# A change to a kernel

A Trainium2 kernel in Tile. Each change is traced through the code before it is run; then its result is given, and at the end why.

## The inputs

The reference program's inputs, by name, type and shape:

~~~text
x: float32 [32, 256, 256]
ctx_1024: float32 [32, 256, 256]
mask_1x1xSxS2_ik0: int32 [1, 1, 256, 256]
L0_attn_Wqa: float32 [256, 64]
L0_attn_Wqb: float32 [64, 256]
L0_attn_Wkva: float32 [256, 32]
L0_attn_Wkvb: float32 [32, 128]
L0_attn_Wout: float32 [256, 256]
L0_attn_bout: float32 [256]
L0_xattn_wq: float32 [256, 256]
L0_xattn_bq: float32 [256]
L0_xattn_wk: float32 [256, 256]
L0_xattn_bk: float32 [256]
L0_xattn_wv: float32 [256, 256]
L0_xattn_bv: float32 [256]
L0_xattn_wo: float32 [256, 256]
L0_xattn_bo: float32 [256]
L0_ffn_w1: float32 [1024, 256]
L0_ffn_b1: float32 [1024]
L0_ffn_w2: float32 [256, 1024]
L0_ffn_b2: float32 [256]
~~~

## The kernel

This version passes the check below.

~~~python
from contextlib import ExitStack
import numpy as np
import concourse.bass as bass
import concourse.tile as tile
from concourse import mybir
from concourse.masks import make_identity
from concourse._compat import with_exitstack
F32 = mybir.dt.float32
F32R = mybir.dt.float32r
BF16 = mybir.dt.bfloat16
F16 = mybir.dt.float16
F8 = mybir.dt.float8e4
I32 = mybir.dt.int32
AF = mybir.ActivationFunctionType
ALU = mybir.AluOpType
AX = mybir.AxisListType
PSUM = bass.MemoryType.PSUM
B, S, E = 32, 256, 256
H, KVH, D = 16, 4, 16
QL, KVL, FF = 64, 32, 1024
P = 128
G = 4
HB = 32
TOK = 2 * S
NI = B * S // TOK
NT = TOK // P
EC = E // P
FC = FF // P
SCALE = D ** -0.5
NEG_CAUSAL = -1.0e30
NEG_MASK = -float(2 ** 32)
HIGHEST = 3.0e38
NO_CAP = float(2 ** 100)
EPS = 1e-5
@with_exitstack
def decoder_layer(
    ctx: ExitStack,
    tc: tile.TileContext,
    x, ctxT, mask,
    w_a, w_q, w_k, w_v, w_out, b_out,
    x_wq, x_bq, x_wk, x_bk, x_wv, x_bv, x_wo, x_bo,
    f_w1, f_b1, f_w2, f_b2,
    cossin, ones2, low, sel,
    out,
):
    nc = tc.nc
    const = ctx.enter_context(tc.tile_pool(name="const", bufs=1))
    act = ctx.enter_context(tc.tile_pool(name="act", bufs=2))
    sm = ctx.enter_context(tc.tile_pool(name="sm", bufs=2))
    p_sc = ctx.enter_context(tc.tile_pool(name="p_sc", bufs=3, space=PSUM))
    p_mm = ctx.enter_context(tc.tile_pool(name="p_mm", bufs=2, space=PSUM))
    def mm_bank(name):
        return p_mm.tile([P, 512], F32, tag="mm", name=name)
    def two_banks(name):
        return p_sc.tile([P, 2, 512], F32, tag="sc", name=name)
    def fetch(t, src):
        nc.sync.dma_start(out=t, in_=src)
        return t
    def load(name, src):
        return fetch(const.tile(list(src.shape), src.dtype, name=name), src)
    def load_x(i):
        xt = act.tile([P, NT, E], F32, tag="x", name=f"x_{i}", bufs=5)
        return fetch(xt, x[i * TOK : (i + 1) * TOK, :].rearrange("(t p) e -> p t e", p=P))
    def load_ctx(i):
        ct = act.tile([P, EC, TOK], F32, tag="ctxT", name=f"ctxT_{i}", bufs=1)
        return fetch(ct, ctxT[:, i * TOK : (i + 1) * TOK].rearrange("(c p) t -> p c t", p=P))
    half = const.tile([P, NT], F32, name="half")
    nc.vector.memset(half, -0.5)
    ident = const.tile([P, P], F32, name="ident")
    make_identity(nc, ident)
    first = load_x(0)
    wa_sb = load("wa_sb", w_a)
    bout_sb = load("bout_sb", b_out)
    wk_f = fetch(sm.tile([P, 2, E], F32, tag="hl", name="wk_f"), w_k)
    wq_f = fetch(sm.tile([P, 2, E], F32, tag="hl", name="wq_f"), w_q)
    cs_sb = load("cs_sb", cossin)
    wv_f = fetch(sm.tile([P, KVH * D], F32, tag="ms", name="wv_f"), w_v)
    low_sb = load("low_sb", low)
    ones2_f = fetch(sm.tile([P, P], F32, tag="ms", name="ones2_f"), ones2)
    sel_f = fetch(act.tile([4 * H, 4, P], F32, tag="oT", name="sel_f"), sel)
    wk_s = const.tile([P, 2, E], F32R, name="wk_s")
    wq_s = [const.tile([P, 2, E], F32R, name=f"wq_{h}") for h in "hl"]
    wv_s = const.tile([P, KVH * D], F32R, name="wv_s")
    ones2_sb = const.tile([P, P], F32R, name="ones2_sb")
    sel_sb = const.tile([4 * H, 4, P], F32R, name="sel_sb")
    causal_qk = const.tile([P, 2, S], BF16, name="causal_qk")
    mb_qk = const.tile([P, 2, S], BF16, name="mb_qk")
    cap_kq = const.tile([P, 2, S], F32, name="cap_kq")
    keep = const.tile([P, S], F32, name="keep")
    w2_q = const.tile([P, FC, E], F8, name="w2_q")
    b2_q = const.tile([P, E], F16, name="b2_q")
    def latent_weights():
        nc.scalar.copy(wq_s[0], wq_f)
        nc.gpsimd.tensor_tensor(wq_s[1], wq_f, wq_s[0].bitcast(F32), ALU.subtract)
        for w, f in ((wk_s, wk_f), (wv_s, wv_f)):
            hi = sm.tile(list(f.shape), F32R, tag="t", name="hi_w")
            nc.scalar.copy(hi, f)
            nc.vector.scalar_tensor_tensor(w, hi.bitcast(F32), low_sb, f, ALU.mult, ALU.add)
    def score_constants():
        nc.vector.tensor_copy(ones2_sb, ones2_f)
        nc.gpsimd.tensor_copy(sel_sb, sel_f)
        tri_f = sm.tile([P, 2, S], F32, tag="t", name="tri_f")
        nc.gpsimd.memset(tri_f, 0.0)
        for c in range(2):
            nc.gpsimd.affine_select(
                out=tri_f[:, c, :], in_=tri_f[:, c, :], compare_op=ALU.is_ge, fill=NEG_CAUSAL,
                base=c * P, pattern=[[-1, S]], channel_multiplier=1,
            )
        nc.vector.tensor_copy(causal_qk, tri_f)
    def striped(name, shape, n, column):
        tiles = []
        for i in range(n):
            t = const.tile(shape, F32, name=f"{name}_{i}")
            nc.gpsimd.memset(t, 0.0)
            if column is not None:
                nc.gpsimd.memset(t[:, :, :, column : column + 1], 1.0)
            tiles.append(t)
        return tiles
    maxima = striped("maxima", [P, 2, 4, HB], 3, None)
    v_self = striped("v_self", [P, NT, KVH, HB], 1, 1)[0]
    v_cross = striped("v_cross", [P, NT, H, HB], 1, 1)[0]
    mask_t = act.tile([P, 2, 2, S], F32, tag="xn", name="mask_t")
    mask_sb = mask_t[:, 0].bitcast(I32)
    w2_f = [
        act.tile([P, FC // 2, E], F32, tag=tag, name=f"w2_f{h}", bufs=1)
        for h, tag in enumerate(("hq", "xnF"))
    ]
    b2_f = sm.tile([P, E], F32, tag="y16", name="b2_f")
    later = {}
    for name, src in (
        ("xwk", x_wk), ("xbk", x_bk), ("xwv", x_wv), ("xbv", x_bv), ("wout", w_out),
        ("xwq", x_wq), ("xbq", x_bq), ("xwo", x_wo), ("xbo", x_bo), ("w1", f_w1), ("b1", f_b1),
    ):
        later[name] = (const.tile(list(src.shape), src.dtype, name=f"{name}_sb"), src)
    xwk_sb, xbk_sb, xwv_sb, xbv_sb, wout_sb, xwq_sb, xbq_sb, xwo_sb, xbo_sb, w1_sb, b1_sb = (
        t for t, _ in later.values()
    )
    def fetch_later(*names):
        for n in names:
            fetch(*later[n])
    def fetch_mask():
        fetch(mask_sb, mask.rearrange("(c p) k -> p c k", p=P))
    def fetch_w2(h):
        fetch(w2_f[h], f_w2[:, h * FC // 2 : (h + 1) * FC // 2, :])
        if h == 1:
            fetch(b2_f, f_b2)
    def cross_mask():
        masked = mask_t[:, 1]
        nc.vector.tensor_scalar(masked, mask_sb, 0.0, None, ALU.is_equal)
        allm = sm.tile([P, 2], F32, tag="ve", name="allm")
        nc.vector.tensor_reduce(allm, masked, AX.X, ALU.min)
        keep_c = sm.tile([P, 2], F32, tag="ve", name="keep_c")
        nc.vector.tensor_scalar(keep_c, allm, -1.0, 1.0, ALU.mult, ALU.add)
        keep_t = act.tile([P, 3, P], F32, tag="oT", name="keep_t")
        nc.vector.memset(keep_t[:, 2], 1.0)
        for c in range(2):
            nc.vector.tensor_scalar(
                masked[:, c, :], masked[:, c, :], keep_c[:, c : c + 1], NEG_MASK,
                ALU.mult, ALU.mult,
            )
            nc.vector.tensor_scalar(
                keep_t[:, c], keep_t[:, 2], keep_c[:, c : c + 1], None, ALU.mult
            )
        nc.vector.tensor_copy(mb_qk, masked)
        return masked, keep_t
    def cross_mask_rows(masked):
        ps = mm_bank("ps_mb")
        for kc in range(2):
            for qc in range(2):
                nc.tensor.transpose(
                    ps[:, kc * S + qc * P : kc * S + (qc + 1) * P],
                    masked[:, qc, kc * P : (kc + 1) * P], ident,
                )
        nc.vector.tensor_scalar(
            cap_kq.rearrange("p c q -> p (c q)"), ps, NO_CAP / -NEG_MASK, NO_CAP, ALU.mult, ALU.add
        )
    def kept_rows(keep_t):
        ps = mm_bank("ps_keep")
        for c in range(2):
            nc.tensor.matmul(
                ps[:, c * P : (c + 1) * P], keep_t[:, c], ident, start=True, stop=True
            )
        nc.vector.tensor_copy(keep, ps[:, :S])
    def values_bias():
        rows = act.tile([P, 3, P], F32, tag="oT", name="bias_rows")
        nc.vector.memset(rows[:, 2], 1.0)
        ps = mm_bank("ps_bias")
        for c in range(EC):
            nc.vector.tensor_scalar(rows[:, c], rows[:, 2], xbv_sb[:, c : c + 1], None, ALU.mult)
            nc.tensor.matmul(
                ps[:, :E], rows[:, c], xwo_sb[:, c, :], start=(c == 0), stop=(c == EC - 1)
            )
        nc.vector.tensor_tensor(xbo_sb, ps[:, :E], xbo_sb, ALU.add)
    def quantized(h):
        nc.vector.tensor_copy(
            w2_q[:, h * FC // 2 : (h + 1) * FC // 2, :], w2_f[h], saturate=False
        )
        if h == 1:
            nc.vector.tensor_copy(b2_q, b2_f)
    class Norm:
        def __init__(self, xin, name):
            self.x, self.name = xin, name
            self.stats = sm.tile([P, NT, 6], F32, tag="stats", name=f"stats_{name}")
            self.mv = sm.tile([P, NT, 2], F32, tag="mv", name=f"mv_{name}")
            self.ve = sm.tile([P, NT], F32, tag="ve", name=f"ve_{name}")
            self.rstd = sm.tile([P, NT], F32, tag="rstd", name=f"rstd_{name}")
            self.shift = sm.tile([P, NT], F32, tag="shift", name=f"shift_{name}")
            self.xn = act.tile([P, NT, E], F32, tag="xn", name=f"xn_{name}")
        def moments(self, t2):
            two = slice(2 * t2, 2 * t2 + 2)
            for t in range(2 * t2, 2 * t2 + 2):
                nc.vector.bn_stats(self.stats[:, t, :], self.x[:, t, :])
                nc.vector.bn_aggr(self.mv[:, t, :], self.stats[:, t, :])
            nc.gpsimd.tensor_scalar(self.ve[:, two], self.mv[:, two, 1], EPS, None, ALU.add)
            nc.gpsimd.tensor_tensor(self.rstd[:, two], self.ve[:, two], half[:, two], ALU.pow)
            nc.gpsimd.tensor_scalar(self.ve[:, two], self.mv[:, two, 0], -1.0, None, ALU.mult)
            nc.gpsimd.tensor_tensor(self.shift[:, two], self.ve[:, two], self.rstd[:, two], ALU.mult)
        def scaled(self, t2, row):
            two = slice(2 * t2, 2 * t2 + 2)
            for t in range(2 * t2, 2 * t2 + 2):
                nc.scalar.activation(
                    self.xn[:, t, :], self.x[:, t, :], AF.Identity,
                    bias=self.shift[:, t : t + 1], scale=self.rstd[:, t : t + 1],
                )
            if row is not None:
                nc.gpsimd.tensor_tensor(
                    self.x[:, two, :], self.x[:, two, :],
                    row.unsqueeze(1).to_broadcast([P, 2, E]), ALU.add,
                )
    def transposed(xn, xnT, c, name):
        ps = mm_bank(f"ps_T_{name}_{c}")
        for t in range(NT):
            nc.tensor.transpose(ps[:, t * P : (t + 1) * P], xn[:, t, c * P : (c + 1) * P], ident)
        nc.scalar.copy(xnT[:, c, :], ps)
    def spread(job, t, part, e):
        queue = nc.scalar if job.first and e == 1 else nc.sync
        queue.dma_start(out=t, in_=part[e * 64 : (e + 1) * 64])
    def queries(job, c, hl):
        for e in range(2):
            g = 2 * c + e
            t = act.tile([P, TOK], F32R, tag=f"q{g}{job.set}", name=f"q{g}_{job.name}", bufs=1)
            rows = t.bitcast(F32).rearrange("(r s) t -> s r t", s=2)
            for s in range(2):
                spread(job, rows[s], hl[:, s, :].bitcast(F32), e)
            job.q[g] = t
    def keys(job, c, hl):
        for e in range(2):
            g = 2 * c + e
            t = act.tile([P, 2, TOK], F32R, tag=f"k{g}{job.set}", name=f"k{g}_{job.name}", bufs=1)
            rows = t.bitcast(F32).rearrange("(r s) h t -> s r h t", s=2)
            for s in range(2):
                spread(job, rows[s], hl.bitcast(F32), e)
            job.k[g] = [t[:, h, :] for h in range(2)]
    def halves(name):
        return sm.tile([P, 2, TOK], F32R, tag="hl", name=f"hl_{name}")
    def split(name, r):
        hl = halves(name)
        nc.scalar.copy(hl[:, 0, :], r)
        nc.gpsimd.tensor_tensor(hl[:, 1, :], r, hl[:, 0, :].bitcast(F32), ALU.subtract)
        return hl
    def rope(name, parts, a, b, r):
        ps = mm_bank(f"ps_r_{name}")
        for m in range(2):
            for n, w in enumerate(parts):
                nc.tensor.matmul(
                    ps[:, m * S : (m + 1) * S], w[:, m, :], a[:, b * S : (b + 1) * S],
                    start=(n == 0), stop=(n == len(parts) - 1),
                )
        t = sm.tile([P, 2, S], F32, tag="t", name=f"t_{name}")
        nc.vector.tensor_tensor(t, ps.rearrange("p (m s) -> p m s", m=2), cs_sb, ALU.mult)
        nc.gpsimd.tensor_tensor(r[:, b * S : (b + 1) * S], t[:, 0, :], t[:, 1, :], ALU.add)
    def dense_pair(ps, t2, lhs, w, chunks):
        for t in range(2):
            for c in range(chunks):
                o = (2 * t2 + t) * P
                nc.tensor.matmul(
                    ps[:, t * E : (t + 1) * E], lhs[:, c, o : o + P], w[:, c, :],
                    start=(c == 0), stop=(c == chunks - 1),
                )
    class Job:
        def __init__(self, name, n, causal):
            self.name, self.set, self.causal, self.first = name, n % 2, causal, n == 0
            self.q, self.k = {}, {}
            self.num = {}
            self.mx, self.nmT, self.wT = {}, {}, {}
    units = [(g, b) for g in range(G) for b in range(2)]
    turn = [0]
    def row_max(job, u):
        g, b = units[u]
        mx = maxima[turn[0] % len(maxima)]
        turn[0] += 1
        pts = [two_banks(f"s1_{job.name}_{u}_{hp}") for hp in range(2)]
        for c in range(2):
            w = (c + 1) * P if job.causal else S
            for n, k_ in enumerate(job.k[g]):
                for j in range(4):
                    r = j * HB
                    nc.tensor.matmul(
                        pts[j // 2][:, j % 2, c * S : c * S + w],
                        job.q[g][r : r + HB, b * S + c * P : b * S + (c + 1) * P],
                        k_[r : r + HB, b * S : b * S + w],
                        start=(c == 0 and n == 0), stop=(c == 1 and n == 1),
                    )
        m = sm.tile([P, 2, 4], F32, tag="m", name=f"m_{job.name}_{u}")
        for j in range(4):
            if j == 2:
                catch_up()
            for c in range(2):
                w = (c + 1) * P if job.causal else S
                ms = sm.tile([P, S], F32, tag="ms", name=f"ms_{job.name}_{u}_{j}_{c}")
                nc.vector.tensor_tensor_reduce(
                    ms[:, :w], pts[j // 2][:, j % 2, c * S : c * S + w],
                    (causal_qk if job.causal else mb_qk)[:, c, :w],
                    -1.0, HIGHEST, ALU.add, ALU.min, m[:, c, j : j + 1],
                )
        nc.gpsimd.tensor_copy(mx.bitcast(F32R)[:, :, :, 0], m)
        nc.gpsimd.tensor_tensor(mx[:, :, :, 1], m, mx[:, :, :, 0], ALU.subtract)
        job.mx[u] = mx
    def max_rows(job, u):
        mx = job.mx.pop(u)
        ps = mm_bank(f"ps_max_{job.name}_{u}")
        for c in range(2):
            nc.tensor.transpose(
                ps[:, c * P : (c + 1) * P], mx[:, c].rearrange("p j r -> p (j r)"), ident
            )
        nmT = sm.tile([P, S], F32R, tag="nmT", name=f"nmT_{job.name}_{u}")
        nc.scalar.copy(nmT, ps[:, :S])
        job.nmT[u] = nmT
    waiting = []
    def capped(wT):
        cap = cap_kq.rearrange("p c q -> p (c q)").unsqueeze(1).to_broadcast([P, 2, 2 * S])
        nc.vector.tensor_tensor(wT, wT, cap, ALU.min)
    def catch_up():
        while waiting:
            capped(waiting.pop(0))
    def weigh(job, u):
        g, b = units[u]
        nmT = job.nmT.pop(u)
        pts = [two_banks(f"s2_{job.name}_{u}_{hp}") for hp in range(2)]
        for c in range(2):
            q0 = c * P if job.causal else 0
            kc = slice(b * S + c * P, b * S + (c + 1) * P)
            for n in range(3):
                for j in range(4):
                    r = j * HB
                    nc.tensor.matmul(
                        pts[j // 2][:, j % 2, c * S : c * S + S - q0],
                        job.k[g][n][r : r + HB, kc] if n < 2 else ones2_sb[r : r + HB, :],
                        job.q[g][r : r + HB, b * S + q0 : (b + 1) * S]
                        if n < 2 else nmT[r : r + HB, q0:S],
                        start=(c == 0 and n == 0), stop=(c == 1 and n == 2),
                    )
        job.wT[u] = pts
    def exponential(job, u, hp):
        n = S + P if job.causal else 2 * S
        for pt in [job.wT[u][hp]]:
            wT = sm.tile([P, 2, 2 * S], F32, tag=f"wT{hp}", name=f"wT_{job.name}_{u}_{hp}")
            nc.scalar.activation(wT[:, :, :n], pt[:, :, :n], AF.Exp, scale=SCALE)
            if job.causal:
                for jj in range(2):
                    o = wT[:, jj, :].rearrange("p (c x) -> p c x", c=4)[:, ::2, :]
                    nc.gpsimd.affine_select(
                        out=o, in_=o, compare_op=ALU.is_ge, fill=0.0, base=0,
                        pattern=[[0, 2], [1, P]], channel_multiplier=-1,
                    )
            elif hp == 0:
                capped(wT)
            else:
                waiting.append(wT)
            job.wT[u][hp] = wT
    def values(job, u):
        g, b = units[u]
        av = mm_bank(f"av_{job.name}_{u}")
        wTs = job.wT.pop(u)
        for c in range(2):
            q0 = c * P if job.causal else 0
            for j in range(4):
                head = g if job.causal else 4 * g + j
                nc.tensor.matmul(
                    av[j * HB : (j + 1) * HB, q0:S],
                    job.v[:, 2 * b + c, head, :],
                    wTs[j // 2][:, j % 2, c * S : c * S + S - q0],
                    start=(c == 0), stop=(c == 1),
                )
        if b == 0:
            job.num[g] = sm.tile([P, TOK], F32, tag="num", name=f"num_{job.name}_{g}", bufs=3)
        nc.scalar.copy(job.num[g][:, b * S : (b + 1) * S], av[:, :S])
        if b == 1:
            gather(job, g, job.num.pop(g))
    def gather(job, g, num):
        if g == 0:
            job.oT = act.tile([P, EC, TOK], F32, tag="oT", name=f"oT_{job.name}")
            job.den = sm.tile([2 * H, S], F32, tag="den", name=f"den_{job.name}")
        for b in range(2):
            nc.sync.dma_start(
                out=job.den[b * H + 4 * g : b * H + 4 * g + 4, :],
                in_=num[1::HB, b * S : (b + 1) * S],
            )
        nc.sync.dma_start(
            out=job.oT[g % 2 * 64 : g % 2 * 64 + 64, g // 2, :],
            in_=num.rearrange("(r s) t -> s r t", s=2)[0],
        )
    def invert(job):
        job.rec_f = sm.tile([2 * H, S], F32, tag="rec", name=f"rec_{job.name}", bufs=1)
        nc.vector.reciprocal(job.rec_f, job.den)
    def rounded(job):
        job.rec = sm.tile([4 * H, S], F32R, tag="rechl", name=f"rechl_{job.name}", bufs=1)
        hi = job.rec[: 2 * H]
        nc.scalar.copy(hi, job.rec_f)
        nc.gpsimd.tensor_tensor(job.rec[2 * H :], job.rec_f, hi.bitcast(F32), ALU.subtract)
    def divide(job, c):
        ps = mm_bank(f"ps_d_{job.name}_{c}")
        for b in range(2):
            nc.tensor.matmul(
                ps[:, b * S : (b + 1) * S], sel_sb[:, 2 * c + b, :], job.rec,
                start=True, stop=True,
            )
        nc.vector.tensor_tensor(job.oT[:, c, :], ps, job.oT[:, c, :], ALU.mult)
    jobs, steps = [], []
    order = [("a", 0), ("a", 1)]
    for i in range(NI - 2):
        order += [("x", i), ("a", i + 2)]
    order += [("x", NI - 2), ("x", NI - 1)]
    where = {}
    for n, (kind, i) in enumerate(order):
        job = Job(f"{kind}{i}", n, kind == "a")
        where[kind, i] = (8 * n, job)
        steps += [(job, u) for u in range(8)]
    places = {}
    def at(pos, fn, rank=0):
        places.setdefault(round(2 * pos), []).append((rank, fn))
    def entries(i):
        s0, ja = where["a", i]
        c0, jx = where["x", i]
        st = {}
        tight = i in (0, NI - 1)
        def load():
            st["x"] = first if i == 0 else load_x(i)
        def ln(name, t2, pos, gap):
            def moments():
                if t2 == 0:
                    st["norm"] = Norm(st["x"], f"{name}{i}")
                st["norm"].moments(t2)
            def scaled():
                st["norm"].scaled(t2, {"a": bout_sb, "x": xbo_sb, "f": None}[name])
            at(pos, moments, 1)
            at(pos + gap, scaled, 1)
        def tr(name):
            def run():
                tag = "xnF" if name == "f" else "xnT"
                st["xnT"] = act.tile([P, EC, TOK], F32, tag=tag, name=f"xnT_{name}{i}", bufs=1)
                for c in range(EC):
                    transposed(st["norm"].xn, st["xnT"], c, f"{name}{i}")
            return run
        def lat():
            ps = mm_bank(f"ps_lat_{i}")
            for c in range(EC):
                nc.tensor.matmul(
                    ps[: QL + KVL, :], wa_sb[:, c, :], st["xnT"][:, c, :],
                    start=(c == 0), stop=(c == EC - 1),
                )
            hl = halves(f"lat_{i}")
            n = QL + KVL
            nc.scalar.copy(hl[:n, 0, :], ps[:n])
            nc.vector.tensor_tensor(hl[:n, 1, :], ps[:n], hl[:n, 0, :].bitcast(F32), ALU.subtract)
            hl = hl.bitcast(F32)
            st["lq"] = sm.tile([P, TOK], F32R, tag="lq", name=f"lq_{i}", bufs=1)
            st["lk"] = sm.tile([P, TOK], F32R, tag="lk", name=f"lk_{i}", bufs=1)
            for s in range(4):
                nc.sync.dma_start(
                    out=st["lk"].bitcast(F32)[s * KVL : (s + 1) * KVL], in_=hl[QL:n, s % 2, :]
                )
            for s in range(2):
                nc.sync.dma_start(
                    out=st["lq"].bitcast(F32)[s * QL : (s + 1) * QL], in_=hl[:QL, s, :]
                )
        def rotated(kind, c, pos):
            def run():
                r = st[kind, c] = sm.tile([P, TOK], F32, tag="r", name=f"r{kind}_{i}_{c}")
                parts = [w[:, :, c * P : (c + 1) * P] for w in (wq_s if kind == "q" else [wk_s])]
                for b in range(2):
                    rope(f"{kind}{i}_{c}_{b}", parts, st["l" + kind], b, r)
            def behind():
                (keys if kind == "k" else queries)(ja, c, split(f"{kind}{i}_{c}", st[kind, c]))
            at(pos, run)
            at(pos + 0.5, behind, 1)
        def value():
            ja.v = v_self
            ps = mm_bank(f"ps_v_{i}")
            for t in range(NT):
                nc.tensor.matmul(
                    ps[:, t * KVH * D : (t + 1) * KVH * D],
                    st["lk"][:, t * P : (t + 1) * P], wv_s, start=True, stop=True,
                )
            nc.scalar.copy(
                ja.v[:, :, :, 0::2],
                ps[:, : NT * KVH * D].rearrange("p (t h d) -> p t h d", t=NT, h=KVH),
            )
        def out_proj(job, w, t2):
            def run():
                ps = mm_bank(f"ps_o_{job.name}_{t2}")
                dense_pair(ps, t2, job.oT, w, EC)
                y = st["x"][:, 2 * t2 : 2 * t2 + 2, :].rearrange("p t e -> p (t e)")
                nc.vector.tensor_tensor(y, ps, y, ALU.add)
            return run
        def ctx_in():
            st["ctx"] = load_ctx(i)
        def xkey(c):
            def run():
                ps = mm_bank(f"ps_xk_{i}_{c}")
                for k in range(EC):
                    nc.tensor.matmul(
                        ps, xwk_sb[:, k, c * P : (c + 1) * P], st["ctx"][:, k, :],
                        start=(k == 0), stop=(k == EC - 1),
                    )
                hl = halves(f"xk{i}_{c}")
                b = xbk_sb[:, c : c + 1]
                nc.scalar.activation(hl[:, 0, :], ps, AF.Identity, bias=b)
                nc.vector.scalar_tensor_tensor(
                    hl[:, 1, :], ps, b, hl[:, 0, :].bitcast(F32), ALU.add, ALU.subtract
                )
                keys(jx, c, hl)
            return run
        def xvalue(t2):
            def run():
                jx.v = v_cross
                ps = mm_bank(f"ps_xv_{i}_{t2}")
                dense_pair(ps, t2, st["ctx"], xwv_sb, EC)
                for t in range(2):
                    nc.scalar.copy(
                        jx.v[:, 2 * t2 + t, :, 0::2],
                        ps[:, t * E : (t + 1) * E].rearrange("p (h d) -> p h d", h=H),
                    )
            return run
        def xquery(c, pos):
            def run():
                ps = mm_bank(f"ps_xq_{i}_{c}")
                for k in range(EC):
                    nc.tensor.matmul(
                        ps, xwq_sb[:, k, c * P : (c + 1) * P], st["xnT"][:, k, :],
                        start=(k == 0), stop=(k == EC - 1),
                    )
                r = sm.tile([P, TOK], F32, tag="r", name=f"rx_{i}_{c}")
                nc.vector.scalar_tensor_tensor(
                    r.rearrange("p (b s) -> p b s", b=2),
                    ps.rearrange("p (b s) -> p b s", b=2), xbq_sb[:, c : c + 1],
                    keep.unsqueeze(1).to_broadcast([P, 2, S]), ALU.add, ALU.mult,
                )
                st["x", c] = r
            at(pos, run)
            at(pos + 0.5, lambda: queries(jx, c, split(f"xq{i}_{c}", st["x", c])), 1)
        def hidden(f):
            def run():
                if f == 0:
                    st["hq"] = act.tile([P, FC, TOK], F8, tag="hq", name=f"hq_{i}", bufs=1)
                ps = mm_bank(f"ps_h_{i}_{f}")
                for c in range(EC):
                    nc.tensor.matmul(
                        ps, w1_sb[:, c, f * P : (f + 1) * P], st["xnT"][:, c, :],
                        start=(c == 0), stop=(c == EC - 1),
                    )
                nc.scalar.activation(
                    st["hq"][:, f, :], ps, AF.Relu, bias=b1_sb[:, f : f + 1], saturate=False
                )
            return run
        def final(t2, pos):
            def run():
                ps = mm_bank(f"ps_y_{i}_{t2}")
                dense_pair(ps, t2, st["hq"], w2_q, FC)
                y16 = sm.tile([P, 2, E], F16, tag="y16", name=f"y16_{i}_{t2}")
                nc.vector.tensor_tensor(
                    y16, ps.rearrange("p (t e) -> p t e", t=2),
                    b2_q.unsqueeze(1).to_broadcast([P, 2, E]), ALU.add,
                )
                y = st["x"][:, 2 * t2 : 2 * t2 + 2, :]
                nc.gpsimd.tensor_tensor(y, y, y16, ALU.add)
            def store():
                o = i * TOK + 2 * t2 * P
                nc.sync.dma_start(
                    out=out[o : o + 2 * P, :].rearrange("(t p) e -> p t e", p=P),
                    in_=st["x"][:, 2 * t2 : 2 * t2 + 2, :],
                )
            at(pos, run)
            at(pos + 0.5, store, 1)
        if i == 0:
            p = dict(load=-16, ln=-14, gap=0.5, tr=-12, lat=-11, k0=-9, q0=-8, k1=0.5, q1=1.5, v=2.5)
        elif i == 1:
            p = dict(load=-12, ln=-0.5, gap=1, tr=2, lat=3, k0=4.5, q0=5.5, k1=6.5, q1=7.5, v=10.5)
            p = {k: v if k == "gap" else v - 8 for k, v in p.items()}
        elif i == 2:
            p = dict(load=-16, ln=-14.5, gap=1, tr=-8, lat=-7, k0=-5.5, q0=-4.5, k1=-3.5, q1=-2.5, v=0.5)
        else:
            p = dict(load=-16, ln=-14.5, gap=1, tr=-11, lat=-10, k0=-7.5, q0=-6.5, k1=-5.5, q1=-4.5, v=0.5)
        at(s0 + p["load"], load)
        for t2 in range(2):
            ln("a", t2, s0 + p["ln"] + t2 * p["gap"], p["gap"])
        at(s0 + p["tr"], tr("a"))
        at(s0 + p["lat"], lat)
        for c in range(EC):
            for kind in "kq":
                rotated(kind, c, s0 + p[f"{kind}{c}"])
        at(s0 + p["v"], value)
        if i in (0, NI - 1):
            p = dict(inv=11.5, div=12.5, o=13, gap=0.5, tr=14.5, q0=15, q1=15.5, k0=10.5, k1=11.5)
        else:
            p = dict(inv=12.5, div=13.5, o=14.5, gap=1, tr=17, q0=17.5, q1=19.5, k0=16, k1=19)
        at(s0 + p["inv"], lambda: invert(ja), 1)
        at(s0 + p["inv"] + 0.5, lambda: rounded(ja), 1)
        p.update(
            {NI - 1: dict(ctx=-8.5, v0=2.5, v1=2.5)}.get(i, dict(ctx=-12, v0=-4, v1=-1))
        )
        p.update({
            NI - 2: dict(inv2=11.5, div2=12.5, o2=13.5, gap2=1, tr2=16, h=[16.5 + f / 2 for f in range(FC)], y0=22.5, y1=23),
            NI - 1: dict(inv2=11.5, div2=13, o2=13.5, gap2=0.5, tr2=15.5, h=[16 + f / 2 for f in range(FC)], y0=20, y1=20.5),
        }.get(i, dict(inv2=11.5, div2=12.5, o2=13.5, gap2=1, tr2=16, h=[17, 18, 19, 20, 21, 22, 23, 26], y0=26.5, y1=31.5)))
        at(c0 + p["ctx"], ctx_in)
        at(c0 + p["inv2"], lambda: invert(jx), 1)
        at(c0 + p["inv2"] + 0.5, lambda: rounded(jx), 1)
        for c in range(EC):
            at(s0 + p["div"], lambda c=c: divide(ja, c))
            at(s0 + p["o"] + c * p["gap"], out_proj(ja, wout_sb, c))
            ln("x", c, s0 + p["o"] + c * p["gap"], p["gap"])
            xquery(c, s0 + p[f"q{c}"])
            at(s0 + p[f"k{c}"], xkey(c))
            at(c0 + p[f"v{c}"], xvalue(c))
            at(c0 + p["div2"], lambda c=c: divide(jx, c))
            at(c0 + p["o2"] + c * p["gap2"], out_proj(jx, xwo_sb, c))
            ln("f", c, c0 + p["o2"] + c * p["gap2"], p["gap2"])
            final(c, c0 + p[f"y{c}"])
        at(s0 + p["tr"], tr("x"))
        at(c0 + p["tr2"], tr("f"))
        for f in range(FC):
            at(c0 + p["h"][f], hidden(f))
    for i in range(NI):
        entries(i)
    at(-11.5, latent_weights)
    at(-9.5, score_constants)
    at(-1, fetch_mask)
    at(0.5, lambda: fetch_later("xwk", "xbk", "xwv", "xbv"))
    at(2.5, lambda: fetch_later("wout", "xwq", "xbq", "xwo", "xbo"))
    for h in range(2):
        at(4 + h, lambda h=h: fetch_w2(h))
    at(6, lambda: fetch_later("w1", "b1"))
    found = []
    at(4, lambda: found.extend(cross_mask()))
    at(5, lambda: cross_mask_rows(found[0]))
    at(5.5, lambda: kept_rows(found[1]))
    at(6.5, values_bias)
    for h in range(2):
        at(7.5 + h, lambda h=h: quantized(h))
    ctx.enter_context(tc.manual_schedule(engines={mybir.EngineType.PE, mybir.EngineType.DVE, mybir.EngineType.Activation, mybir.EngineType.Pool, mybir.EngineType.SP}))
    n = len(steps)
    for p in range(min(places), max(places) + 1):
        s, b = p // 2, p % 2
        got = lambda lag: steps[s - lag] if s >= 0 and 0 <= s - lag < n else None
        if b == 0:
            if got(0):
                row_max(*got(0))
            else:
                catch_up()
            if got(1):
                max_rows(*got(1))
        else:
            if got(2):
                weigh(*got(2))
                exponential(*got(2), 0)
            if got(3):
                values(*got(3))
            if got(2):
                exponential(*got(2), 1)
        for _, fn in sorted(places.get(p, []), key=lambda place: place[0]):
            fn()
def _column(b):
    return np.ascontiguousarray(b.reshape(-1, P).T)
def _chunks(w):
    return np.ascontiguousarray(w.reshape(-1, P, w.shape[1]).transpose(1, 0, 2))
def _swap(w):
    return w.reshape(w.shape[0], -1, 2)[:, :, ::-1].reshape(w.shape)
def _both(w):
    return np.ascontiguousarray(np.stack([w, _swap(w)], axis=1))
def _constants():
    inv = (np.float32(1.0) / np.float32(10000.0) ** (np.arange(0, D, 2, dtype=np.float32) / np.float32(D))).astype(np.float32)
    f = np.outer(np.arange(S, dtype=np.float32), inv).astype(np.float32)
    cs = np.zeros((P // D, D, 2, S), np.float32)
    c, s = np.cos(f).T, np.sin(f).T
    cs[:, 0::2, 0], cs[:, 1::2, 0] = c, c
    cs[:, 0::2, 1], cs[:, 1::2, 1] = -s, s
    sel = np.zeros((2, 2, 2, 8, 2, 2, 8, D), np.float32)
    for b in range(2):
        for c in range(2):
            for h in range(8):
                sel[:, b, c, h, c, b, h] = 1.0
    low = np.zeros((P, 1), np.float32)
    low[2 * KVL :] = -1.0
    ones2 = np.zeros((4, HB, P), np.float32)
    ones2[:, :2] = 1.0
    return {"cossin": cs.reshape(P, 2, S), "ones2": ones2.reshape(P, P), "low": low, "sel": sel.reshape(4 * H, 4, P)}
def _layout(a):
    wkvb = a["L0_attn_Wkvb"].reshape(KVL, KVH, D, 2)
    every = lambda b: np.ascontiguousarray(np.broadcast_to(b, (P, b.shape[0])))
    return {
        "x": a["x"].reshape(B * S, E),
        "ctxT": np.ascontiguousarray(a["ctx_1024"].reshape(B * S, E).T),
        "mask": a["mask_1x1xSxS2_ik0"].reshape(S, S),
        "w_a": _chunks(np.concatenate([a["L0_attn_Wqa"], a["L0_attn_Wkva"]], axis=1)),
        "w_q": np.tile(_both(a["L0_attn_Wqb"]), (2, 1, 1)),
        "w_k": np.tile(_both(np.repeat(wkvb[..., 0], H // KVH, axis=1).reshape(KVL, H * D)), (4, 1, 1)),
        "w_v": np.tile(wkvb[..., 1].reshape(KVL, KVH * D), (4, 1)),
        "w_out": _chunks(a["L0_attn_Wout"]),
        "b_out": every(a["L0_attn_bout"]),
        "x_wq": _chunks(a["L0_xattn_wq"].T),
        "x_bq": _column(a["L0_xattn_bq"]),
        "x_wk": _chunks(a["L0_xattn_wk"].T),
        "x_bk": _column(a["L0_xattn_bk"]),
        "x_wv": _chunks(a["L0_xattn_wv"].T),
        "x_bv": _column(a["L0_xattn_bv"]),
        "x_wo": _chunks(a["L0_xattn_wo"].T),
        "x_bo": every(a["L0_xattn_bo"]),
        "f_w1": _chunks(a["L0_ffn_w1"].T),
        "f_b1": np.ascontiguousarray(a["L0_ffn_b1"].reshape(FC, P).T),
        "f_w2": _chunks(a["L0_ffn_w2"].T),
        "f_b2": every(a["L0_ffn_b2"]),
        **_constants(),
    }
def kernel(**inputs):
    import concourse.bacc as _bacc
    from concourse.bass_utils import run_bass_kernel_spmd as _run
    arrays = _layout({k: np.asarray(v) for k, v in inputs.items()})
    nc = _bacc.Bacc("TRN2", target_bir_lowering=False, num_devices=1)
    feeds, args = {}, []
    for name, v in arrays.items():
        v = np.ascontiguousarray(v)
        feeds[f"in_{name}"] = v
        args.append(
            nc.dram_tensor(f"in_{name}", v.shape, mybir.dt.from_np(v.dtype), kind="ExternalInput").ap()
        )
    args.append(nc.dram_tensor("out_y", (B * S, E), F32, kind="ExternalOutput").ap())
    with tile.TileContext(nc) as tc:
        decoder_layer(tc, *args)
    r = _run(nc, [feeds], core_ids=[0])
    return r.results[0]["out_y"].reshape(B, S, E)
~~~

## The check

Each version is built for the chip and then run in the instruction-level simulator with its race detector on. The run must end, and the outputs must be finite and agree with the reference within bounds. A version can fail by a data race, a semaphore race, a deadlock, NaN or inf, wrong values, a read of memory that it has not written, or a refusal by the build. The simulator fills memory that was never written with NaN and refuses most reads of bytes that still belong to an earlier tile. Tile gives a tile its slot at its first write; tiles of one tag take their slots in the order in which the code first writes them, while other ready work may be reordered; a deadlock over slots is found when the kernel is built. The race detector takes semaphore waits and drains, with what follows from them, as order. Queue order serves between TensorE's matmuls and transposes, except in the row-tile case below; on another engine it does not order a compute instruction's write after an earlier compute instruction's read, whatever the distance. It also counts as data races, when nothing orders them, two engines on one PSUM bank and 32-partition quadrant, reads included; two matmuls from different row tiles of one tiling mode into one bank and quadrant; and two Pool instructions in which different Q7 cores both read or both write the same 16 partitions, the cores being counted from each operand's start partition. A wait on an engine's compute instruction covers its earlier compute instructions. Most reads of SBUF or PSUM bytes last written under another tensor's name are refused, padding included.

## Change 1, to the kernel above

~~~diff
--- before.py
+++ after.py
@@ -68,15 +68,16 @@
     nc.vector.memset(half, -0.5)
     ident = const.tile([P, P], F32, name="ident")
     make_identity(nc, ident)
+    mask_t = act.tile([P, 2, 2, S], F32, tag="x", name="mask_t", bufs=5)
     first = load_x(0)
     wa_sb = load("wa_sb", w_a)
     bout_sb = load("bout_sb", b_out)
-    wk_f = fetch(sm.tile([P, 2, E], F32, tag="hl", name="wk_f"), w_k)
-    wq_f = fetch(sm.tile([P, 2, E], F32, tag="hl", name="wq_f"), w_q)
+    wk_f = fetch(sm.tile([P, 2, E], F32, tag="hl", name="wk_f", bufs=3), w_k)
+    wq_f = fetch(sm.tile([P, 2, E], F32, tag="hl", name="wq_f", bufs=3), w_q)
     cs_sb = load("cs_sb", cossin)
-    wv_f = fetch(sm.tile([P, KVH * D], F32, tag="ms", name="wv_f"), w_v)
+    wv_f = fetch(sm.tile([P, KVH * D], F32, tag="ms", name="wv_f", bufs=1), w_v)
     low_sb = load("low_sb", low)
-    ones2_f = fetch(sm.tile([P, P], F32, tag="ms", name="ones2_f"), ones2)
+    ones2_f = fetch(sm.tile([P, P], F32, tag="nmT", name="ones2_f"), ones2)
     sel_f = fetch(act.tile([4 * H, 4, P], F32, tag="oT", name="sel_f"), sel)
     wk_s = const.tile([P, 2, E], F32R, name="wk_s")
     wq_s = [const.tile([P, 2, E], F32R, name=f"wq_{h}") for h in "hl"]
@@ -85,7 +86,7 @@
     sel_sb = const.tile([4 * H, 4, P], F32R, name="sel_sb")
     causal_qk = const.tile([P, 2, S], BF16, name="causal_qk")
     mb_qk = const.tile([P, 2, S], BF16, name="mb_qk")
-    cap_kq = const.tile([P, 2, S], F32, name="cap_kq")
+    cap_kq = const.tile([P, 2, S], BF16, name="cap_kq")
     keep = const.tile([P, S], F32, name="keep")
     w2_q = const.tile([P, FC, E], F8, name="w2_q")
     b2_q = const.tile([P, E], F16, name="b2_q")
@@ -116,16 +117,15 @@
                 nc.gpsimd.memset(t[:, :, :, column : column + 1], 1.0)
             tiles.append(t)
         return tiles
-    maxima = striped("maxima", [P, 2, 4, HB], 3, None)
+    maxima = striped("maxima", [P, 2, 4, HB], 2, None)
     v_self = striped("v_self", [P, NT, KVH, HB], 1, 1)[0]
     v_cross = striped("v_cross", [P, NT, H, HB], 1, 1)[0]
-    mask_t = act.tile([P, 2, 2, S], F32, tag="xn", name="mask_t")
     mask_sb = mask_t[:, 0].bitcast(I32)
     w2_f = [
         act.tile([P, FC // 2, E], F32, tag=tag, name=f"w2_f{h}", bufs=1)
         for h, tag in enumerate(("hq", "xnF"))
     ]
-    b2_f = sm.tile([P, E], F32, tag="y16", name="b2_f")
+    b2_f = sm.tile([P, E], F32, tag="y16", name="b2_f", bufs=1)
     later = {}
     for name, src in (
         ("xwk", x_wk), ("xbk", x_bk), ("xwv", x_wv), ("xbv", x_bv), ("wout", w_out),
@@ -147,9 +147,9 @@
     def cross_mask():
         masked = mask_t[:, 1]
         nc.vector.tensor_scalar(masked, mask_sb, 0.0, None, ALU.is_equal)
-        allm = sm.tile([P, 2], F32, tag="ve", name="allm")
+        allm = const.tile([P, 2], F32, name="allm")
         nc.vector.tensor_reduce(allm, masked, AX.X, ALU.min)
-        keep_c = sm.tile([P, 2], F32, tag="ve", name="keep_c")
+        keep_c = const.tile([P, 2], F32, name="keep_c")
         nc.vector.tensor_scalar(keep_c, allm, -1.0, 1.0, ALU.mult, ALU.add)
         keep_t = act.tile([P, 3, P], F32, tag="oT", name="keep_t")
         nc.vector.memset(keep_t[:, 2], 1.0)
@@ -205,7 +205,7 @@
             self.ve = sm.tile([P, NT], F32, tag="ve", name=f"ve_{name}")
             self.rstd = sm.tile([P, NT], F32, tag="rstd", name=f"rstd_{name}")
             self.shift = sm.tile([P, NT], F32, tag="shift", name=f"shift_{name}")
-            self.xn = act.tile([P, NT, E], F32, tag="xn", name=f"xn_{name}")
+            self.xn = act.tile([P, NT, E], F32, tag="xn", name=f"xn_{name}", bufs=1)
         def moments(self, t2):
             two = slice(2 * t2, 2 * t2 + 2)
             for t in range(2 * t2, 2 * t2 + 2):
@@ -252,7 +252,7 @@
                 spread(job, rows[s], hl.bitcast(F32), e)
             job.k[g] = [t[:, h, :] for h in range(2)]
     def halves(name):
-        return sm.tile([P, 2, TOK], F32R, tag="hl", name=f"hl_{name}")
+        return sm.tile([P, 2, TOK], F32R, tag="hl", name=f"hl_{name}", bufs=3)
     def split(name, r):
         hl = halves(name)
         nc.scalar.copy(hl[:, 0, :], r)
@@ -303,11 +303,9 @@
                     )
         m = sm.tile([P, 2, 4], F32, tag="m", name=f"m_{job.name}_{u}")
         for j in range(4):
-            if j == 2:
-                catch_up()
             for c in range(2):
                 w = (c + 1) * P if job.causal else S
-                ms = sm.tile([P, S], F32, tag="ms", name=f"ms_{job.name}_{u}_{j}_{c}")
+                ms = sm.tile([P, S], F32, tag="ms", name=f"ms_{job.name}_{u}_{j}_{c}", bufs=1)
                 nc.vector.tensor_tensor_reduce(
                     ms[:, :w], pts[j // 2][:, j % 2, c * S : c * S + w],
                     (causal_qk if job.causal else mb_qk)[:, c, :w],
@@ -327,12 +325,11 @@
         nc.scalar.copy(nmT, ps[:, :S])
         job.nmT[u] = nmT
     waiting = []
-    def capped(wT):
+    def catch_up():
         cap = cap_kq.rearrange("p c q -> p (c q)").unsqueeze(1).to_broadcast([P, 2, 2 * S])
-        nc.vector.tensor_tensor(wT, wT, cap, ALU.min)
-    def catch_up():
         while waiting:
-            capped(waiting.pop(0))
+            wT = waiting.pop(0)
+            nc.vector.tensor_tensor(wT, wT, cap, ALU.min)
     def weigh(job, u):
         g, b = units[u]
         nmT = job.nmT.pop(u)
@@ -354,7 +351,7 @@
     def exponential(job, u, hp):
         n = S + P if job.causal else 2 * S
         for pt in [job.wT[u][hp]]:
-            wT = sm.tile([P, 2, 2 * S], F32, tag=f"wT{hp}", name=f"wT_{job.name}_{u}_{hp}")
+            wT = sm.tile([P, 2, 2 * S], F32, tag=f"wT{hp}", name=f"wT_{job.name}_{u}_{hp}", bufs=3)
             nc.scalar.activation(wT[:, :, :n], pt[:, :, :n], AF.Exp, scale=SCALE)
             if job.causal:
                 for jj in range(2):
@@ -363,8 +360,6 @@
                         out=o, in_=o, compare_op=ALU.is_ge, fill=0.0, base=0,
                         pattern=[[0, 2], [1, P]], channel_multiplier=-1,
                     )
-            elif hp == 0:
-                capped(wT)
             else:
                 waiting.append(wT)
             job.wT[u][hp] = wT
@@ -383,14 +378,14 @@
                     start=(c == 0), stop=(c == 1),
                 )
         if b == 0:
-            job.num[g] = sm.tile([P, TOK], F32, tag="num", name=f"num_{job.name}_{g}", bufs=3)
+            job.num[g] = sm.tile([P, TOK], F32, tag="num", name=f"num_{job.name}_{g}")
         nc.scalar.copy(job.num[g][:, b * S : (b + 1) * S], av[:, :S])
         if b == 1:
             gather(job, g, job.num.pop(g))
     def gather(job, g, num):
         if g == 0:
             job.oT = act.tile([P, EC, TOK], F32, tag="oT", name=f"oT_{job.name}")
-            job.den = sm.tile([2 * H, S], F32, tag="den", name=f"den_{job.name}")
+            job.den = sm.tile([2 * H, S], F32, tag="den", name=f"den_{job.name}", bufs=1)
         for b in range(2):
             nc.sync.dma_start(
                 out=job.den[b * H + 4 * g : b * H + 4 * g + 4, :],
@@ -436,7 +431,7 @@
         tight = i in (0, NI - 1)
         def load():
             st["x"] = first if i == 0 else load_x(i)
-        def ln(name, t2, pos, gap):
+        def ln(name, t2, pos, pos2):
             def moments():
                 if t2 == 0:
                     st["norm"] = Norm(st["x"], f"{name}{i}")
@@ -444,7 +439,7 @@
             def scaled():
                 st["norm"].scaled(t2, {"a": bout_sb, "x": xbo_sb, "f": None}[name])
             at(pos, moments, 1)
-            at(pos + gap, scaled, 1)
+            at(pos2, scaled, 1)
         def tr(name):
             def run():
                 tag = "xnF" if name == "f" else "xnT"
@@ -567,7 +562,7 @@
             def run():
                 ps = mm_bank(f"ps_y_{i}_{t2}")
                 dense_pair(ps, t2, st["hq"], w2_q, FC)
-                y16 = sm.tile([P, 2, E], F16, tag="y16", name=f"y16_{i}_{t2}")
+                y16 = sm.tile([P, 2, E], F16, tag="y16", name=f"y16_{i}_{t2}", bufs=1)
                 nc.vector.tensor_tensor(
                     y16, ps.rearrange("p (t e) -> p t e", t=2),
                     b2_q.unsqueeze(1).to_broadcast([P, 2, E]), ALU.add,
@@ -583,50 +578,48 @@
             at(pos, run)
             at(pos + 0.5, store, 1)
         if i == 0:
-            p = dict(load=-16, ln=-14, gap=0.5, tr=-12, lat=-11, k0=-9, q0=-8, k1=0.5, q1=1.5, v=2.5)
+            p = dict(load=-16, m=(-14, -13.5), n=(-13, -12.5), tr=-12, lat=-11, k=(-9, 0.5), q=(-8, 1.5), v=2.5)
         elif i == 1:
-            p = dict(load=-12, ln=-0.5, gap=1, tr=2, lat=3, k0=4.5, q0=5.5, k1=6.5, q1=7.5, v=10.5)
-            p = {k: v if k == "gap" else v - 8 for k, v in p.items()}
-        elif i == 2:
-            p = dict(load=-16, ln=-14.5, gap=1, tr=-8, lat=-7, k0=-5.5, q0=-4.5, k1=-3.5, q1=-2.5, v=0.5)
+            p = dict(load=-20, m=(-8.5, -7.5), n=(-7.5, -6.5), tr=-6, lat=-5, k=(-3.5, -1.5), q=(-2.5, -0.5), v=2.5)
         else:
-            p = dict(load=-16, ln=-14.5, gap=1, tr=-11, lat=-10, k0=-7.5, q0=-6.5, k1=-5.5, q1=-4.5, v=0.5)
+            p = dict(load=-27, m=(-20.5, -18.5), n=(-16.5, -15.5), tr=-14, lat=-13, k=(-11.5, -6.5), q=(-10.5, -5.5), v=1)
         at(s0 + p["load"], load)
-        for t2 in range(2):
-            ln("a", t2, s0 + p["ln"] + t2 * p["gap"], p["gap"])
+        for c in range(2):
+            ln("a", c, s0 + p["m"][c], s0 + p["n"][c])
         at(s0 + p["tr"], tr("a"))
         at(s0 + p["lat"], lat)
         for c in range(EC):
             for kind in "kq":
-                rotated(kind, c, s0 + p[f"{kind}{c}"])
+                rotated(kind, c, s0 + p[kind][c])
         at(s0 + p["v"], value)
         if i in (0, NI - 1):
-            p = dict(inv=11.5, div=12.5, o=13, gap=0.5, tr=14.5, q0=15, q1=15.5, k0=10.5, k1=11.5)
+            p = dict(inv=11.5, div=12.5, o=(13, 13.5), n=(13.5, 14), tr=14.5, q=(-1, -0.5), k=(-5, -4), ctx=-8, v=(3.5, 4))
+            if i == 0:
+                p.update(ctx=-13, v=(-2, 0))
         else:
-            p = dict(inv=12.5, div=13.5, o=14.5, gap=1, tr=17, q0=17.5, q1=19.5, k0=16, k1=19)
+            p = dict(inv=12, div=14.5, o=(15.5, 16.5), n=(18.5, 18.5), tr=20, q=(-3, -1), k=(-8, 1), ctx=-13, v=(-2, 0))
+            if i == NI - 2:
+                p.update(k=(-8, -1.5), v=(-2, -0.5))
+        p.update({
+            NI - 2: dict(inv2=13, div2=14.5, o2=(15.5, 16.5), n2=(16.5, 17.5), tr2=18, h=[18.5 + f / 2 for f in range(FC)], y=(23.5, 24)),
+            NI - 1: dict(inv2=12.5, div2=14, o2=(14.5, 15), n2=(15, 15.5), tr2=16.5, h=[17 + f / 2 for f in range(FC)], y=(21, 21.5)),
+        }.get(i, dict(inv2=13, div2=14.5, o2=(15.5, 16.5), n2=(16.5, 17.5), tr2=18, h=(19, 19.5, 20, 20.5, 21, 21.5, 22, 23), y=(25.5, 26.5))))
         at(s0 + p["inv"], lambda: invert(ja), 1)
         at(s0 + p["inv"] + 0.5, lambda: rounded(ja), 1)
-        p.update(
-            {NI - 1: dict(ctx=-8.5, v0=2.5, v1=2.5)}.get(i, dict(ctx=-12, v0=-4, v1=-1))
-        )
-        p.update({
-            NI - 2: dict(inv2=11.5, div2=12.5, o2=13.5, gap2=1, tr2=16, h=[16.5 + f / 2 for f in range(FC)], y0=22.5, y1=23),
-            NI - 1: dict(inv2=11.5, div2=13, o2=13.5, gap2=0.5, tr2=15.5, h=[16 + f / 2 for f in range(FC)], y0=20, y1=20.5),
-        }.get(i, dict(inv2=11.5, div2=12.5, o2=13.5, gap2=1, tr2=16, h=[17, 18, 19, 20, 21, 22, 23, 26], y0=26.5, y1=31.5)))
         at(c0 + p["ctx"], ctx_in)
         at(c0 + p["inv2"], lambda: invert(jx), 1)
         at(c0 + p["inv2"] + 0.5, lambda: rounded(jx), 1)
         for c in range(EC):
             at(s0 + p["div"], lambda c=c: divide(ja, c))
-            at(s0 + p["o"] + c * p["gap"], out_proj(ja, wout_sb, c))
-            ln("x", c, s0 + p["o"] + c * p["gap"], p["gap"])
-            xquery(c, s0 + p[f"q{c}"])
-            at(s0 + p[f"k{c}"], xkey(c))
-            at(c0 + p[f"v{c}"], xvalue(c))
+            at(s0 + p["o"][c], out_proj(ja, wout_sb, c))
+            ln("x", c, s0 + p["o"][c], s0 + p["n"][c])
+            xquery(c, c0 + p["q"][c])
+            at(c0 + p["k"][c], xkey(c))
+            at(c0 + p["v"][c], xvalue(c))
             at(c0 + p["div2"], lambda c=c: divide(jx, c))
-            at(c0 + p["o2"] + c * p["gap2"], out_proj(jx, xwo_sb, c))
-            ln("f", c, c0 + p["o2"] + c * p["gap2"], p["gap2"])
-            final(c, c0 + p[f"y{c}"])
+            at(c0 + p["o2"][c], out_proj(jx, xwo_sb, c))
+            ln("f", c, c0 + p["o2"][c], c0 + p["n2"][c])
+            final(c, c0 + p["y"][c])
         at(s0 + p["tr"], tr("x"))
         at(c0 + p["tr2"], tr("f"))
         for f in range(FC):
@@ -650,26 +643,31 @@
         at(7.5 + h, lambda h=h: quantized(h))
     ctx.enter_context(tc.manual_schedule(engines={mybir.EngineType.PE, mybir.EngineType.DVE, mybir.EngineType.Activation, mybir.EngineType.Pool, mybir.EngineType.SP}))
     n = len(steps)
+    sums = {}
+    for k, (job, u) in enumerate(steps):
+        sums.setdefault(k + (3 if job.causal else 4), []).append((job, u))
     for p in range(min(places), max(places) + 1):
         s, b = p // 2, p % 2
         got = lambda lag: steps[s - lag] if s >= 0 and 0 <= s - lag < n else None
         if b == 0:
             if got(0):
                 row_max(*got(0))
-            else:
-                catch_up()
             if got(1):
                 max_rows(*got(1))
         else:
             if got(2):
                 weigh(*got(2))
                 exponential(*got(2), 0)
-            if got(3):
-                values(*got(3))
+            for unit in sums.get(s, []):
+                values(*unit)
             if got(2):
                 exponential(*got(2), 1)
-        for _, fn in sorted(places.get(p, []), key=lambda place: place[0]):
-            fn()
+        for rank in range(2):
+            for r, fn in places.get(p, []):
+                if r == rank:
+                    fn()
+            if b == 0 and rank == 0:
+                catch_up()
 def _column(b):
     return np.ascontiguousarray(b.reshape(-1, P).T)
 def _chunks(w):
~~~

### Trace

1. The hunks, in order.
   - `mask_t` moves from tag "xn" to tag "x" (5 slots).
   - "hl" goes to 3 slots and "ms" to 1. `ones2_f` moves to "nmT".
   - `cap_kq` becomes BF16, `maxima` 2 tiles, and "y16" 1 slot.
   - `allm` and `keep_c` move to const. "xn" goes to 1 slot.
   - `catch_up` leaves the middle of `row_max`, and both halves of a cross unit go to `waiting`.
   - "wT0" and "wT1" go to 3 slots, "num" to 2, "den" to 1.
   - The position tables are rewritten, and `ln` takes `pos2`.
   - `values` runs at lag 3 (causal) or 4 (cross) through `sums`. `catch_up` runs after rank 0 of each even half-step.

2. Does SBUF still hold? Bytes per partition:
   - const: 51,968, with 2 `maxima` of 1,024, `cap_kq` 1,024, `v_cross` 8,192, `w1` 8,192 and the two new small tiles 64.
   - act: x 20,480, ctxT 4,096, oT 8,192, xn 4,096, hq 4,096, xnF 4,096, xnT 4,096, q 16,384, k 32,768, in all 98,304.
   - sm: hl 12,288, ms 1,024, nmT 2,048, t 4,096, small statistics 512, num 4,096, den, rec and rechl 3,072, lq and lk 4,096, r 4,096, wT 24,576, y16 1,024, in all 60,928.
   - The sum is 211,200. The Trainium skill's SBUF page gives about 208 KiB usable, 212,992. It fits by about 1,600. PSUM stays at 3·2+2 = 8 banks.

3. Job places. NI = 16. For i ≥ 2, a_i starts at s0 = 16i−8; x_i starts at c0 = 16i+16 up to i = 14, and x15 at 248.

4. Tag "x": does the mask starve a load? First writes: x0 in the set-up (`first = load_x(0)`), x1 at −12, x2 at −3, mask at −1, x3 at 13, x4 at 29. x0 is stored last at 16+27 = 43, so x4 cannot have its slot. The mask's readers are `cross_mask` (4) and `cross_mask_rows` (5), so that slot is free by 29, and allocation is from the pool of free slots. Then x5 loads at 45 after x0's store at 43, x6 at 61 after 59, and x15 at 205 after x10's 203. A strict rotation would lock here; a free pool does not.

5. Tag "wT", 3 slots. Unit k writes at k+2.5; cross units are read at k+4.5. At step s the half hp=0 is written before `values` of unit s−4, so units s−2, s−3 and s−4 fill exactly three slots. Capping: both halves are queued at k+2.5, `catch_up` runs at k+3, and the matmuls read at k+4.5. The last unit, 255, is capped at 258 and read at 259.5; the loop runs past 269. No unit is read uncapped.

6. Two units in one step. At s = 27, `sums` holds x0 u7 (23+4) and a2 u0 (24+3), in that order. "num" then holds x0's g3 and a2's g0: two slots, x0's g2 having been gathered at 25.5. It suffices.

7. "den", 1 slot. a0 is inverted at 11.5 and a1's first gather is 12.5. a1 is inverted at 20 and x0 gathers at 21.5. x0 is inverted at 16+13 = 29, but a2's first gather (u1, k=25) is issued at 28.5, before it. Can that lock? The SP DMA waits for DVE's `reciprocal` on x0's `den`, whose last DMA was issued at 27.5. Before that reciprocal DVE has the rope product of a3 at 28.5 (its `lk` sent at 27), `row_max` of a2 u5 (keys sent at 18), and the x1 query at 29 (xnT from 28). None needs a DMA queued behind the blocked one. Invert of x0 stands first of rank 1. SP merely stalls. Last trip: a15 gathers at 236.5, x13 inverts at 237, with the same shape.

8. Keys, one slot per group and set. a3's `keys` c=0 are issued at 29, while a2's g1 is last read by `weigh` of u3 at 29.5. SP waits on PE. That `weigh` needs `nmT` from ACT and a score bank freed by DVE, neither behind this DMA. c=1 comes at 34, after u7's `weigh` at 33.5. x15 uses set 1: its keys at 243 and 244 follow a15's last `weigh` at 241.5. Order holds.

9. "xn", 1 slot. Middle pattern relative to s0: a is written −16.5 to its transpose at −14; x 18.5 to 20; f 40.5 to 42. Modulo 16 these are 15.5–18, 2.5–4 and 8.5–10, disjoint. Ends: x0 13.5–14.5 against a2 7.5–10; x15 245.5–246.5, f14 256.5–258, f15 263–264.5. Two Norms' statistics overlap at most, and those tags keep 2 slots.

10. Shared inputs.
   - xnT: a1 2–3, a2 10–11, x0 14.5–15.5, a3 26–27, x1 28–31.
   - lk: a2's `lat` at 11 follows a1's `value` at 10.5; afterwards `value` is s0+1 and the next `lat` s0+3.
   - ctxT: x_i's last use is c0+1, the next load c0+3; x14 ends at 239.5 and x15 loads at 240.
   - `v_self`: a1 writes at 10.5 after `values` of a0 u7 in that half-step, and reads from 11.5.
   - `v_cross`: x15 writes at 251.5 after x14's last `values` there and at 252, read from 252.5.
   - oT: x0's first gather at 21.5 takes a0's slot; a2's at 28.5 follows a1's projection at 24.5; x14's at 245.5 follows x13's at 240.5.

11. Smaller places. `cap_kq` holds only 0 and 2^100, both exact in bf16, and VectorE converts on read. The two `maxima` alternate: unit s+2 rewrites one after the transpose at s+1, and Tile adds that wait. `ms` and `y16` at one slot cost waits only. `wv_f` and `ones2_f` are consumed by −9.5, before the first `ms` and `nmT`; each later tile writes what it reads. `b2_f` is read at 8.5, the first `y16` is at 41.5. Every use of a changed tag names the same `bufs`.

12. Late jobs: x14's hidden layer 258.5–262, outputs 264 and 264.5; x15's transpose 264.5, hidden from 265, outputs 269 and 269.5. hq's reader at 264.5 is issued before its next writer at 265.

13. Forecast: a pass. The riskiest accesses are the early `den` gather and x4's load. The first is closed by `at(c0 + p["inv2"], lambda: invert(jx), 1)`, which needs nothing queued behind it; the second by the mask's last read at 5 and allocation from free slots.

Verdict before the run: it passes the check (chance of passing: 82 in 100).

### Result

The version passed the check. It also gave the right result on a Trainium2 chip.

## Why change 1 passed

A near version deadlocked:

~~~text
DeadlockException: Deadlock detected!
Tile xn_a1_268 (needed by I-331, InstActivation from kernel.py::221) is waiting for a slot of tag 'xn' of pool 'act' (bufs=1); all of that tag's slots are held by mask_t_119.
If the tiles on a line above must be live at the same time, raise bufs= for their tag or give some of them another tag.
  line 736, in kernel: with tile.TileContext(nc) as tc:
~~~

From that version to this one:

~~~diff
--- before.py
+++ after.py
@@ -69,4 +69,5 @@
     ident = const.tile([P, P], F32, name="ident")
     make_identity(nc, ident)
+    mask_t = act.tile([P, 2, 2, S], F32, tag="x", name="mask_t", bufs=5)
     first = load_x(0)
     wa_sb = load("wa_sb", w_a)
@@ -120,5 +121,4 @@
     v_self = striped("v_self", [P, NT, KVH, HB], 1, 1)[0]
     v_cross = striped("v_cross", [P, NT, H, HB], 1, 1)[0]
-    mask_t = act.tile([P, 2, 2, S], F32, tag="xn", name="mask_t", bufs=1)
     mask_sb = mask_t[:, 0].bitcast(I32)
     w2_f = [
@@ -148,7 +148,7 @@
         masked = mask_t[:, 1]
         nc.vector.tensor_scalar(masked, mask_sb, 0.0, None, ALU.is_equal)
-        allm = sm.tile([P, 2], F32, tag="ve", name="allm")
+        allm = const.tile([P, 2], F32, name="allm")
         nc.vector.tensor_reduce(allm, masked, AX.X, ALU.min)
-        keep_c = sm.tile([P, 2], F32, tag="ve", name="keep_c")
+        keep_c = const.tile([P, 2], F32, name="keep_c")
         nc.vector.tensor_scalar(keep_c, allm, -1.0, 1.0, ALU.mult, ALU.add)
         keep_t = act.tile([P, 3, P], F32, tag="oT", name="keep_t")
~~~

The easiest break was the single "xn" slot. `mask_t` is filled by `at(-1, fetch_mask)` and last read by the transposes of `cross_mask_rows` at 5. Norm a1, with s0 = 8, first writes `xn` at 0.5, and its transposes run at 2. In the near version both tiles share "xn" with bufs=1, so the ACTIVATE waits for the mask's slot. The mask's last readers stand on the PE queue behind a1's transposes, which need that ACTIVATE. This is the message: `xn_a1_268` waits, slot held by `mask_t_119`.

Here `mask_t = act.tile([P, 2, 2, S], F32, tag="x", name="mask_t", bufs=5)` puts it beside x0, x1, x2 and x3: five tiles, five slots. x4 loads at 29, long after 5. The passing kernel before the change had two "xn" slots, which protected the old placement.

The deciding rule is in the message and the manual queue order in the code: a tag cannot hold more tiles than its slots when the releasing reads are queued behind work that needs the waiting write.

Moving `allm` and `keep_c` to `const` likely prevents a second lock: `ve_a2` is held from 3.5 to 5.5, and `allm` takes the other slot at 4, so `keep_c` would find none (not run).

The trace in hindsight. The forecast was right. Step 4 decided it: it counts the five tiles of "x" and closes x4's load by the mask's last read at 5. Step 9 checks "xn" but skips a1's span, 0.5 to 2, the very tile in the near message; its listed spans recount correctly. No step tests `allm` and `keep_c` against "ve". Step 12 is false: "outputs 264 and 264.5" and "hq's reader at 264.5". With c0 = 240 and y=(23.5, 24) the outputs run at 263.5 and 264; 264 and 264.5 are their stores. The last reader at 264 still precedes the writer at 265. The result settles the doubts over the early `den` gather, the free-slot reuse in "x" and the margin of about 1,600 bytes.

To carry over. When a change cuts a tag to one slot under a manual schedule, list every tile of that tag, one-time set-up tiles included, and check that each one's last read is not queued, directly or through other queues, behind the next one's first write or its dependants.
